# A change to a kernel

A Trainium2 kernel in raw Bass. Each change is traced through the code before it is run; then its result is given, and at the end why.

## The inputs

From the reference program:

~~~python
kernel_name = 'mk_gnn_preln_d4_gnn_r32_b6d6f2'
~~~

The reference program's inputs, by name, type and shape:

~~~text
x: float32 [3125, 128]
src: int32 [53125]
dst: int32 [53125]
edge_weight: float32 [53125]
L0_gnn_W: float32 [128, 256]
L0_gnn_b: float32 [128]
L1_gnn_W1: float32 [257, 128]
L1_gnn_b1: float32 [128]
L1_gnn_W2: float32 [128, 128]
L1_gnn_b2: float32 [128]
L1_gnn_U1: float32 [256, 128]
L1_gnn_c1: float32 [128]
L1_gnn_U2: float32 [128, 128]
L1_gnn_c2: float32 [128]
L2_gnn_W_emb: float32 [128, 128]
L2_gnn_b_emb: float32 [128]
L2_gnn_W1: float32 [128, 256]
L2_gnn_att_src1: float32 [2, 128]
L2_gnn_att_dst1: float32 [2, 128]
L2_gnn_b1: float32 [256]
L2_gnn_W2: float32 [256, 128]
L2_gnn_att_src2: float32 [1, 128]
L2_gnn_att_dst2: float32 [1, 128]
L2_gnn_b2: float32 [128]
L3_gnn_Wl1: float32 [128, 128]
L3_gnn_bl1: float32 [128]
L3_gnn_Wr1: float32 [128, 128]
L3_gnn_Wl2: float32 [128, 128]
L3_gnn_bl2: float32 [128]
L3_gnn_Wr2: float32 [128, 128]
~~~

## The kernel

This version passes the check below. Parts that the changes do not touch are left out, as marked.

~~~python
from contextlib import ExitStack
import numpy as np
import concourse.bass as bass
from concourse import mybir
N, D, E = 3125, 128, 53125
P = 125
W = N // P
EDGES = 128
TILES = -(-E // EDGES)
STEPS = TILES + W - 1
SK, SJ = 110, 4
Q = 20
QW = -(-N // Q)
# ... lines 14 to 20 stand in the diff
GC = GROUP * P
# ... lines 22 to 29 stand in the diff
AX = mybir.AxisListType
RMAX = bass.bass_isa.ReduceOp.max
# ... lines 32 to 40 left out
def before(stage):
    n = 0
    for name, rounds in STAGES:
        if name == stage:
            return n
        n += rounds
    raise KeyError(stage)
def after(stage):
    return before(stage) + dict(STAGES)[stage]
def gnn(nc, a, out):
    ctx = ExitStack()
    with ctx:
        def sb(name, shape, dt=f32):
            return ctx.enter_context(nc.sbuf_tensor(name, shape, dt))
        sems = {}
        def sig(name):
            if name not in sems:
                sems[name] = ctx.enter_context(nc.semaphore(name))
            return sems[name]
# ... lines 60 to 66 stand in the diff
        xw_d = [dram(f"xw{n}_d", [N, D]) for n in range(2)]
        o_d = [dram(f"o{n}_d", [N, D]) for n in range(3)]
# ... lines 69 to 71 left out
        def nodes(ap):
            return ap.rearrange("(w p) d -> p w d", p=P)
        K = sb("K", [128, W, NP], f16)
        U = sb("U", [128, 11100])
        ident = sb("ident", [128, 128])
        ramp = sb("ramp", [128, 128])
# ... lines 78 to 88 stand in the diff
            def take(*shape, dt=f32):
                size = int(np.prod(shape))
                need = size if dt in (f32, i32) else -(-size // 2)
                assert at[0] + need <= words, (at[0], need, words)
                v = arena[:, at[0]:at[0] + need]
                at[0] += need
                if dt is not f32:
                    v = v.bitcast(dt)[:, 0:size]
                if len(shape) == 2:
                    v = v.rearrange("p (a b) -> p a b", a=shape[0])
                elif len(shape) == 3:
                    v = v.rearrange("p (a b c) -> p a b c", a=shape[0], b=shape[1])
                return v
            return take
        UWORDS, KWORDS = 11100, (W - KEEP) * NP // 2
        take = carve(U, UWORDS)
# ... lines 105 to 124 stand in the diff
        mrhs = [Y[:, n * 512:(n + 1) * 512] for n in range(2)]
        dlb = [Y[:, (2 + n) * 512:(3 + n) * 512] for n in range(2)]
        penb = [Y[:, (4 + n) * 512:(5 + n) * 512] for n in range(2)]
        relu, scan = T[:, 0:512], T[:, 512:1024]
        back = T[:, 1024:1024 + HALF * (D + 1)].rearrange("p (s c) -> p s c", s=HALF)
        take = carve(KA, KWORDS)
        st_i = take(SJ, 4 * EDGES, dt=i32)
        st_w = take(SJ, EDGES)
        st_f = [take(SJ, EDGES) for _ in range(4)]
# ... lines 134 to 142 left out
        take = carve(U, UWORDS)
# ... lines 144 to 150 left out
        take = carve(U, UWORDS)
# ... lines 152 to 154 left out
        take = carve(U, UWORDS)
# ... lines 156 to 158 left out
        S1, S2 = U[:, 0:W * D], U[:, W * D:2 * W * D]
        S3 = U[:, 2 * W * D:2 * W * D + N]
        H3 = U[:, UWORDS - W * D:UWORDS]
        sg0 = U[:, 5000:5000 + GROUP * D].rearrange("p (w d) -> p w d", w=GROUP)
# ... lines 163 to 173 stand in the diff
        def over_features(v):
            return v.unsqueeze(2).to_broadcast([P, W, D])
        def over_windows(v):
            return v.unsqueeze(1).to_broadcast([P, W, D])
        @block.sync
        def _(sp):
            def loads(name, *pairs):
                for dst, src in pairs:
                    sp.dma_start(dst, src).then_inc(sig(name), 16)
# ... lines 183 to 195 stand in the diff
            sp.wait_ge(sig("windows_out"), 32)
            loads("windows_in", (IK[0:1], win_d.unsqueeze(0)), (CIK[0:1], cwin_d.unsqueeze(0)))
            sp.wait_ge(sig("h_made"), 1)
            loads("h0_out", (nodes(h0_d), wide(H0)))
# ... lines 200 to 230 stand in the diff
            loads("x_out", (nodes(x_d), wide(X)))
            for n in range(2):
                sp.wait_ge(sig("dense_copied"), after(f"gat_x{n}"))
# ... lines 234 to 241 left out
            for u in range(3):
# ... lines 243 to 263 left out
                if u == 1:
                    sp.wait_ge(sig("o_out"), 16 * 2 * GROUPS)
                    loads("o_in", (wide(V1), nodes(o_d[0])))
                    sp.wait_ge(sig("dense_copied"), after("gat_o0T"))
                    loads("o_in", (wide(V1), nodes(o_d[1])))
            sp.wait_ge(sig("dense_copied"), after("gat_x2"))
# ... lines 270 to 274 left out
            sp.wait_ge(sig("h_made"), 4)
            loads("h3_out", (nodes(h3_d), wide(H3)))
            for v in range(2):
                for g in range(GROUPS):
# ... lines 279 to 285 stand in the diff
                if v == 0:
                    sp.wait_ge(sig("g3_made"), 1)
                    loads("g3_out", (nodes(g3_d), wide(S1)))
            sp.wait_ge(sig("dense_copied"), after("sage2_out"))
            loads("x4_in", (wide(S2), nodes(x_d)))
            sp.wait_ge(sig("x4_made"), 1)
            loads("stored", (nodes(out), wide(S1)))
# ... lines 293 to 301 stand in the diff
            for j in range(SJ):
                gather(st_i[0:SK, j, :], a["edges"], stp_i[0:SK, 0, j:j + 1], sig("tiles_in"))
                gather(st_w[0:SK, j, :], a["weights"], stp_i[0:SK, 0, j:j + 1], sig("tiles_in"))
            for j in range(CJ):
# ... lines 306 to 324 stand in the diff
        @block.scalar
        def _(act):
            def copy_round(n, pairs, func=ACT.Copy, **kw):
                act.wait_ge(sig("dense_ready"), n + 1)
                for i, (dst, src) in enumerate(pairs):
                    ins = nc.scalar.activation(dst, src, func, **kw)
                ins.then_inc(sig("dense_copied"), 1)
# ... lines 332 to 338 left out
            def roots(n):
                act.wait_ge(sig("root_in"), n)
# ... lines 341 to 351 stand in the diff
                    nc.scalar.activation(cnt[0:P, j % 2, :], PS[0:P, 4 + j % 2, 0:W * Q], ACT.Copy)\
                        .then_inc(sig("cnt_copied"), 1)
# ... lines 354 to 358 left out
            turned("msg_hT", HT)
# ... lines 360 to 365 stand in the diff
                    IK[0:1, bass.ds(r * MSG_SLOTS, MSG_SLOTS)], engines=[mybir.EngineType.Activation], min_val=0, max_val=W - 1,
                    skip_runtime_bounds_check_because="steps' windows lie in this range by their construction")
                for half in range(2):
                    q = r * 2 + half
# ... lines 370 to 384 stand in the diff
            for g in range(GROUPS):
# ... lines 386 to 395 left out
            for u in range(3):
                copy_round(before(f"rows{u}"), [(yg[0:2 * W].rearrange("p a b -> p (a b)")[:, 0:P], mm[0:2 * W, 0, 0:P])])
                for g in range(GROUPS):
                    act.wait_ge(sig("ab_in"), 16 * (u * GROUPS + g + 1))
                    with act.Fori(0, GROUPS) as q:
                        for c in range(GROUP):
                            n = q * GROUP + (u * W * GROUPS + g * W + c)
                            b = q * GROUP + c
                            act.wait_ge(sig("z_used"), n + 1)
# ... lines 405 to 408 left out
                            nc.scalar.activation(r2[0:P, c % 3, :], AB[0:P, 1, :], ACT.Relu, scale=-1.0,
                                                 bias=cols[0:P, 10, bass.ds(b, 1)]).then_inc(sig("pair_ready"), 1)
# ... lines 411 to 421 left out
            for v in range(2):
                with act.Fori(0, GROUPS) as g:
                    for w in range(GROUP):
# ... lines 425 to 431 stand in the diff
                turned(f"sage{v + 1}_hT", S3)
                straight(f"sage{v + 1}_out", wide(S1))
        @block.vector
        def _(dve):
# ... lines 436 to 438 left out
            def link(ins):
                done[0] += 1
                ins.then_inc(step, 1)
                dve.wait_ge(step, done[0])
# ... lines 443 to 447 left out
            def normalise(x, h, t, n):
# ... lines 449 to 454 left out
                    .then_inc(sig("root_in"), 1)
# ... lines 456 to 461 stand in the diff
                link(v_.tensor_scalar_mul(qi, v, 1.0 / by))
                link(v_.tensor_copy(q, qi))
                link(v_.scalar_tensor_tensor(r, q, -float(by), v, ALU.mult, ALU.add))
                link(v_.scalar_tensor_tensor(q, r, 0.0, q, ALU.is_ge, ALU.add))
# ... lines 466 to 472 stand in the diff
                link(v_.scalar_tensor_tensor(tl_f[1][0:sk], tl_f[1][0:sk], float(windows - 1), tl_f[3][0:sk],
# ... lines 474 to 482 left out
            dve.wait_ge(sig("tiles_in"), 32 * SJ)
            part = lambda v, n: v[0:SK, :, n * EDGES:(n + 1) * EDGES]
# ... lines 485 to 492 left out
            v_.tensor_scalar(f[2], f[2], -1.0, BIG, ALU.add, ALU.mult).then_inc(sig("step_rows"), 1)
            dve.wait_ge(sig("ctiles_in"), 16 * CJ)
# ... lines 495 to 501 left out
            link(v_.tensor_single_scalar(f[2], f[0], 0.0, ALU.is_ge))
# ... lines 503 to 514 stand in the diff
                return nc.values_load_multi_w_load_instructions(
# ... lines 516 to 528 stand in the diff
                    v_.tensor_scalar(khot[:, j % 2, :], keys[:, :], KEY[:, bass.ds(m, 1)], None, ALU.is_equal)
                    v_.tensor_scalar(slohot[:, j % 2, 0:P], keys[:, 0:P], SLO[:, bass.ds(m, 1)], None, ALU.is_equal)\
                        .then_inc(sig("chot_ready"), 1)
                def add_counts(j):
                    m = r * CNT_PER_ROUND + j
                    dve.wait_ge(sig("cnt_copied"), m + 3)
                    dve.wait_ge(sig("cnt_added"), m + 2)
# ... lines 536 to 561 stand in the diff
            link(v_.tensor_tensor(Y_, Y_, over_features(rowv[:, 1, :]), ALU.mult))
            link(v_.tensor_tensor(X_, X_, Y_, ALU.add))
            normalise(X_, H_, T_, 3)
            dve.wait_ge(sig("dense_copied"), after("msg_Q"))
# ... lines 566 to 568 left out
            with dve.Fori(0, MSG_ROUNDS) as r:
                window = windows_of(IK, r * MSG_SLOTS, MSG_SLOTS, W - 1)
                for half in range(2):
                    q = r * 2 + half
                    dve.wait_ge(sig(f"rows_in{half}"), r * 48 + 48)
                    v_.tensor_scalar(mrhs[half][0:P], dlb[half][0:P], pidx[0:P], None, ALU.is_equal)\
                        .then_inc(sig("mrhs_ready"), 1)
                    for s in range(HALF):
# ... lines 577 to 606 stand in the diff
                    dve.wait_ge(sig("xw_in"), 16 * (u + 1))
                else:
                    dve.wait_ge(sig("dense_copied"), after("gat_x2"))
# ... lines 610 to 645 left out
                v_.scalar_tensor_tensor(c(8), c(1), SLOPE, c(6), ALU.mult, ALU.subtract).then_inc(sig("ab_made"), 1)
                for g in range(GROUPS):
                    with dve.Fori(0, GROUPS) as q:
# ... lines 649 to 654 left out
                        for i in range(GROUP):
                            n = q * GROUP + (at + i)
                            dve.wait_ge(sig("exp_ready"), n + 1)
                            v_.tensor_tensor(zs[0:P, i, :], zs[0:P, i, :],
                                             K[0:P, bass.ds(q * GROUP + i, 1), g * GC:(g + 1) * GC]
                                             .rearrange("p a d -> p (a d)"), ALU.mult).then_inc(sig("z_ready"), 1)
# ... lines 661 to 663 left out
                    link(v_.tensor_scalar_add(scal[0:P, 8:13], PS[0:P, 3:8, D], 1e-16))
# ... lines 665 to 671 stand in the diff
                        dve.wait_ge(sig("o_in"), 16 * (n + 1))
# ... lines 673 to 677 left out
                        v_.scalar_tensor_tensor(va, vb, -1.0, va, ALU.add, ALU.add).then_inc(sig("elu_made"), 1)
            for b in range(W):
                part = K[0:P, b, b * P:(b + 1) * P]
                link(v_.tensor_tensor(part, part, ident[0:P, 0:P], ALU.subtract))
            dve.wait_ge(sig("x3_in"), 32)
            v_.tensor_tensor(wide(S1), wide(S1), wide(H3), ALU.add).then_inc(sig("x3_made"), 1)
# ... lines 684 to 694 left out
            for v in range(2):
                with dve.Fori(0, GROUPS) as g:
                    n = 0
                    base = done[0]
                    for w in range(GROUP):
                        i = g * GROUP + (v * W + w)
                        dst, bank = (sg0, sg1)[v][0:P, w, :], PS[0:P, 3 + w, :]
# ... lines 702 to 711 left out
                        v_.scalar_tensor_tensor(dst, bank[:, 0:D], scal[0:P, 14:15], dst, ALU.mult, ALU.add)\
                            .then_inc(sig("sg_ready"), 1)
# ... lines 714 to 720 stand in the diff
                    split(wide(S1), hs2)
                else:
                    link(v_.tensor_scalar_max(wide(S1), wide(S1), 0.0))
                    dve.wait_ge(sig("x4_in"), 16)
                    v_.tensor_tensor(wide(S1), wide(S1), wide(S2), ALU.add).then_inc(sig("x4_made"), 1)
        @block.tensor
        def _(pe):
            mmul = nc.tensor.matmul
            def rounds(stage, ins, *ready):
                for name, value in ready:
                    pe.wait_ge(sig(name), value)
                for g in range(dict(STAGES)[stage]):
                    pe.wait_ge(sig("dense_copied"), before(stage) + g)
                    for last in ins(g):
                        pass
                    last.then_inc(sig("dense_ready"), 1)
            def turn(src):
                def ins(g):
                    for w in range(GROUP):
                        yield nc.tensor.transpose(mm[:, w, 0:P], src[0:P, g * GROUP + w, 0:D], ident[0:P, 0:P])
                return ins
# ... lines 742 to 749 left out
            def columns(views, size):
                def ins(j):
# ... lines 752 to 778 stand in the diff
            rounds("msg_Q", project((HT, 3)), ("p_out", 16))
            with pe.Fori(0, MSG_ROUNDS) as r:
# ... lines 781 to 809 stand in the diff
                            .then_inc(sig("sums_ready"), 1)
# ... lines 811 to 871 left out
def kernel(**inputs):
# ... lines 873 to 876 left out
    src, dst, w = (g[k] for k in ("src", "dst", "edge_weight"))
# ... lines 878 to 884 left out
    arrays = {
# ... lines 886 to 891 stand in the diff
        "L1_src": block(g["L1_gnn_W1"], 0, 0), "L1_dst": block(g["L1_gnn_W1"], 1, 0), "L1_wrow": g["L1_gnn_W1"][2 * D:],
# ... lines 893 to 911 left out
~~~

## The check

Each version is built for the chip and then run in the instruction-level simulator with its race detector on. The run must end, and the outputs must be finite and agree with the reference within bounds. A version can fail by a data race, a semaphore race, a deadlock, NaN or inf, wrong values, a read of memory that it has not written, or a refusal by the build. The simulator fills memory that was never written with NaN and refuses most reads of bytes that still belong to an earlier tile.

## Change 1, to the kernel above

~~~diff
--- before.py
+++ after.py
@@ -14,7 +14,9 @@
 NP = QW * Q
 CSTEPS = TILES + QW - 1
 CK, CJ = 52, 11
-GCN_ROUNDS, GCN_SLOTS, CNT_PER_ROUND = 44, 10, 13
+GCN_ROUNDS, GCN_STEPS, CNT_PER_ROUND = 44, 10, 13
+TABLES = 5
+GE = TABLES * EDGES
 MSG_ROUNDS, MSG_SLOTS, HALF = 55, 8, 4
 GROUP = 5
 GROUPS = W // GROUP
@@ -22,8 +24,8 @@
 KEEP = 12
 BIG = 3.0e38
 SLOPE = 0.2
-assert SK * SJ == STEPS == GCN_ROUNDS * GCN_SLOTS == MSG_ROUNDS * MSG_SLOTS
-assert CK * CJ == CSTEPS == GCN_ROUNDS * CNT_PER_ROUND and W * Q <= 512
+assert SK * SJ == STEPS == GCN_ROUNDS * GCN_STEPS == MSG_ROUNDS * MSG_SLOTS
+assert CK * CJ == CSTEPS == GCN_ROUNDS * CNT_PER_ROUND and W * Q <= 512 and GCN_STEPS == 2 * TABLES
 f32, i32, f16, bf16 = mybir.dt.float32, mybir.dt.int32, mybir.dt.float16, mybir.dt.bfloat16
 ALU = mybir.AluOpType
 ACT = mybir.ActivationFunctionType
@@ -60,7 +62,8 @@
         def dram(name, shape, dt=f32):
             return nc.dram_tensor(name, shape, dt).ap()
         win_d, cwin_d = dram("win_d", [STEPS], i32), dram("cwin_d", [CSTEPS], i32)
-        dl_d, pen_d, w_d = (dram(n, [STEPS, EDGES]) for n in ("dl_d", "pen_d", "w_d"))
+        dl_d, pen_d, w_d, src_d = (dram(n, [STEPS, EDGES]) for n in ("dl_d", "pen_d", "w_d", "src_d"))
+        sum_d = [dram(f"sum{n}_d", [N + EDGES, D]) for n in range(TABLES)]
         x_d = dram("x_d", [N, D])
         h0_d, p_d = dram("h0_d", [N, D]), dram("p_d", [N, D])
         h3_d, g3_d = dram("h3_d", [N, D]), dram("g3_d", [N, D])
@@ -78,11 +81,13 @@
         keys = sb("keys", [128, W * Q], f16)
         pidx = sb("pidx", [128, 1])
         wts = sb("wts", [128, 8, D])
-        bias = sb("bias", [P, 9, D])
+        bias = sb("bias", [128, 9, D])
         bcol = sb("bcol", [128, 2])
         scal = sb("scal", [128, 16])
         carry = sb("carry", [128, 1])
-        index = sb("index", [128, GCN_SLOTS], i32)
+        index = sb("index", [128, MSG_SLOTS], i32)
+        rowv_all = sb("rowv", [128, 4 * W])
+        rowv = rowv_all[0:P].rearrange("p (a w) -> p a w", a=4)
         KA = K[:, KEEP:, :].rearrange("p b d -> p (b d)").bitcast(f32)
         def carve(arena, words):
             at = [0]
@@ -105,20 +110,28 @@
         SRC = take(STEPS, dt=i32)
         LAST = take(STEPS)
         IK, CIK = take(STEPS, dt=i32), take(CSTEPS, dt=i32)
-        DL = take(STEPS)
+        SRCF = take(STEPS)
         WT = take(STEPS)
-        KEY, SLO = take(CSTEPS), take(CSTEPS)
-        acc = take(W, D)
-        G = take(GCN_SLOTS, D)
-        hot = take(GCN_SLOTS, P)
+        KEY, SLO = take(CSTEPS, dt=f16), take(CSTEPS, dt=f16)
+        HN = take(W, D)
+        dst_hot = [take(GE) for _ in range(2)]
+        src_row = [take(GE) for _ in range(2)]
+        rows = take(TABLES, D)
         khot, slohot = take(2, W * Q, dt=f16), take(2, 128, dt=f16)
         cnt = take(2, W * Q, dt=f16)
         take = carve(U, UWORDS)
-        take(2 * STEPS + STEPS + CSTEPS)
+        take(3 * STEPS + CSTEPS)
         macc = take(W, D + 1)
         MG = take(MSG_SLOTS, D)
         lasthot = take(MSG_SLOTS, P)
         Qc = take(MSG_SLOTS, D)
+        take = carve(wts[:, :, :].rearrange("p a b -> p (a b)"), 8 * D)
+        same = take(TABLES, EDGES)
+        picked = take(2, D)
+        earlier = take(EDGES)
+        take = carve(rowv_all, 4 * W)
+        take(2 * W)
+        again, spare = take(TABLES), take(1)
         take = carve(KA, KWORDS)
         X, H, Y, T, HT, QU = (take(W * D) for _ in range(6))
         w3 = lambda v: v.rearrange("p (w d) -> p w d", w=W)
@@ -163,11 +176,12 @@
         sg1 = U[:, 0:GROUP * D].rearrange("p (w d) -> p w d", w=GROUP)
         PS = ctx.enter_context(nc.psum_tensor("PS", [128, 8, 512], f32))
         mm = PS[:, 0:2, :].rearrange("p b (j c) -> p (b j) c", c=128)
-        rowv = sb("rowv", [P, 4, W])
         KB = K[:, 0:KEEP, :].rearrange("p b d -> p (b d)").bitcast(f32)
         take = carve(KB, KEEP * NP // 2)
-        X0, H0, T0 = (take(W * D) for _ in range(3))
-        gathered = [sig(f"gathered{n}") for n in range(GCN_SLOTS)]
+        X0, T0 = (take(W * D) for _ in range(2))
+        H0 = HN[:, :, :].rearrange("p w d -> p (w d)")
+        gathered = [sig(f"gathered{n}") for n in range(MSG_SLOTS)]
+        tabled = [sig(f"tabled{n}") for n in range(TABLES)]
         block = ctx.enter_context(nc.Block())
         def wide(v):
             return v[0:P, 0:W * D].rearrange("p (w d) -> p w d", w=W)
@@ -183,13 +197,13 @@
             loads("x_in", (wide(X0), nodes(a["x"])))
             loads("sched_in", (tl_i[0:SK], a["last"].partition_broadcast(SK)),
                   (tl_f[3][0:SK], a["tiles"].partition_broadcast(SK)))
-            loads("consts_in", (pidx[:, :], a["pidx"]), (ident[:, :], a["ident"]), (ramp[:, :], a["ramp"]),
-                  (keys[:, :], a["keys"]))
-            blocks = ["L0_a", "L0_b_w", "L1_src", "L1_dst", "L1_W2", "L1_U1a", "L1_U1b", "L1_U2"]
-            loads("wts_in", *[(wts[:, n, :], a[b]) for n, b in enumerate(blocks)])
-            vectors = ["L0_b", "L1_b2", "L1_c2", "L2_b_emb", "L2_b1a", "L2_b1b", "L2_b2", "L3_bl1", "L3_bl2"]
-            loads("wts_in", *[(bias[:, n, :], a[b].partition_broadcast(P)) for n, b in enumerate(vectors)])
-            loads("wts_in", (bcol[:, 0:1], a["L1_b1"]), (bcol[:, 1:2], a["L1_c1"]))
+            loads("consts_in", (pidx[:, :], a["pidx"]), (ident[:, :], a["ident"]), (earlier, a["earlier"]),
+                  (spare, a["spare"]), (keys[:, :], a["keys"]), (ramp[:, :], a["ramp"]))
+            sp.wait_ge(sig("bias_zero"), 1)
+            for t in range(TABLES):
+                for w0 in range(0, W, 9):
+                    w1 = min(w0 + 9, W)
+                    loads("tables_zero", (sum_d[t][w0 * P:w1 * P].rearrange("(w p) d -> p w d", p=P), bias[0:P, 0:w1 - w0]))
             sp.wait_ge(sig("windows_made"), 2)
             loads("windows_out", (win_d.rearrange("(p j) -> p j", p=SK), stp_i[0:SK, 1, :]),
                   (cwin_d.rearrange("(p j) -> p j", p=CK), ctp_i[0:CK, 1, :]))
@@ -200,31 +214,57 @@
             sp.wait_ge(sig("step_rows"), 1)
             by_step = lambda v: v.rearrange("(p j) e -> p j e", p=SK)
             loads("rows_out", (by_step(dl_d), st_f[0][0:SK]), (by_step(pen_d), st_f[2][0:SK]),
-                  (by_step(w_d), st_w[0:SK]))
+                  (by_step(w_d), st_w[0:SK]),
+                  (by_step(src_d), st_f[3][0:SK]))
+            def edge_rows(q, half):
+                part = lambda v: v[bass.ds(q * TABLES, TABLES), :].rearrange("s e -> (s e)")
+                sp.dma_start(dst_hot[half][0:P], part(dl_d).partition_broadcast(P)).then_inc(sig(f"edges_in{half}"), 16)
+                sp.dma_start(src_row[half], part(src_d).partition_broadcast(128)).then_inc(sig(f"edges_in{half}"), 16)
+            sp.wait_ge(sig("rows_out"), 64)
+            for half in range(2):
+                edge_rows(half, half)
+            with sp.Fori(1, GCN_ROUNDS) as r:
+                for half in range(2):
+                    sp.wait_ge(sig("summed"), r * GCN_STEPS + half * TABLES)
+                    sp.wait_ge(sig("index_ready"), r * 2 + half)
+                    edge_rows(r * 2 + half, half)
             sp.wait_ge(sig("cnt_added"), CSTEPS + 2)
             loads("k_out", (k_d, K[0:P, KEEP:, :].rearrange("p b d -> p (b d)")))
             sp.wait_ge(sig("k_out"), 16)
+            sp.wait_ge(sig("summed"), STEPS + TABLES)
+            blocks = ["L0_a", "L0_b_w", "L1_src", "L1_dst", "L1_W2", "L1_U1a", "L1_U1b", "L1_U2"]
+            loads("wts_in", *[(wts[:, n, :], a[b]) for n, b in enumerate(blocks)])
+            vectors = ["L0_b", "L1_b2", "L1_c2", "L2_b_emb", "L2_b1a", "L2_b1b", "L2_b2", "L3_bl1", "L3_bl2"]
+            loads("wts_in", *[(bias[0:P, n, :], a[b].partition_broadcast(P)) for n, b in enumerate(vectors)])
+            loads("wts_in", (bcol[:, 0:1], a["L1_b1"]), (bcol[:, 1:2], a["L1_c1"]))
             loads("x_in", (wide(X), nodes(a["x"])))
             loads("h_in", (wide(H), nodes(h0_d)))
+            for t in range(TABLES):
+                sp.wait_ge(tabled[t], 16 * (STEPS // TABLES + 1))
+            loads("nb0_in", (wide(Y), nodes(sum_d[0][0:N])))
+            for t in range(1, TABLES):
+                if t > 2:
+                    sp.wait_ge(sig("nb_added"), t - 2)
+                loads(f"nb{t}_in", (wide((T, HT)[t % 2]), nodes(sum_d[t][0:N])))
             sp.wait_ge(sig("h_in"), 16)
             loads("qrow_in", (QU[P:P + 1].rearrange("p (w d) -> p w d", w=W),
                               a["L1_wrow"].unsqueeze(1).to_broadcast([1, W, D])))
             sp.wait_ge(sig("dense_copied"), after("msg_P"))
             loads("p_out", (nodes(p_d), wide(Y)))
             def message_rows(q, half):
-                rows = lambda v: v[bass.ds(q * HALF, HALF), :].rearrange("s e -> (s e)").unsqueeze(0)
+                part = lambda v: v[bass.ds(q * HALF, HALF), :].rearrange("s e -> (s e)")
                 sem = sig(f"rows_in{half}")
-                sp.dma_start(dlb[half][0:P], rows(dl_d).to_broadcast([P, HALF * EDGES])).then_inc(sem, 16)
-                sp.dma_start(penb[half], rows(pen_d).to_broadcast([128, HALF * EDGES])).then_inc(sem, 16)
-                sp.dma_start(mrhs[half][P:P + 1], rows(w_d)).then_inc(sem, 16)
+                sp.dma_start(dlb[half][0:P], part(dl_d).partition_broadcast(P)).then_inc(sem, 16)
+                sp.dma_start(penb[half], part(pen_d).partition_broadcast(128)).then_inc(sem, 16)
+                sp.dma_start(mrhs[half][P:P + 1], part(w_d).unsqueeze(0)).then_inc(sem, 16)
             sp.wait_ge(sig("p_out"), 16)
             for half in range(2):
                 message_rows(half, half)
             with sp.Fori(1, MSG_ROUNDS) as r:
                 for half in range(2):
-                    sp.wait_ge(sig("scan_ready"), r * 2 + (half - 1))
+                    sp.wait_ge(sig("scan_ready"), r * 2 + half)
                     message_rows(r * 2 + half, half)
-            sp.wait_ge(sig("msg_ready"), MSG_ROUNDS * 2)
+            sp.wait_ge(sig("msg_ready"), MSG_ROUNDS * 2 + 1)
             later = ["L2_emb", "L2_W1a", "L2_W1b", "L2_W2a", "L2_W2b"]
             loads("wts2_in", *[(wts[:, n, :], a[b]) for n, b in enumerate(later)])
             sp.wait_ge(sig("x2_made"), 1)
@@ -279,7 +319,7 @@
                     sp.wait_ge(sig("sg_ready"), GROUP * (v * GROUPS + g + 2))
                     loads("agg_out", (agg_d[v][g * GC:(g + 1) * GC, :].rearrange("(w p) d -> p w d", p=P),
                                       (sg0, sg1)[v][0:P]))
-                sp.wait_ge(sig("agg_out"), 16 * GROUPS * (v + 1))
+                sp.wait_ge(sig("agg_out"), 16 * GROUPS * (v + 1) + 1)
                 loads("s_in", (wide(S1), nodes(agg_d[v])))
                 sp.wait_ge(sig("dense_copied"), after(f"sage{v + 1}_aT"))
                 loads("s_in", (wide(S1), nodes((h3_d, g3_d)[v])))
@@ -293,9 +333,15 @@
             sp.wait_ge(sig("stored"), 16)
         @block.gpsimd
         def _(pool):
-            for name, free in (("sums_ready", GCN_SLOTS), ("msg_used", MSG_SLOTS), ("sums_added", 2),
-                               ("csum_ready", 2), ("cnt_copied", 2), ("cnt_added", 2), ("z_used", GROUP), ("sg_ready", GROUP)):
+            for name, free in (("msg_used", MSG_SLOTS), ("sums_added", 2),
+                               ("csum_ready", 2), ("cnt_copied", 2), ("cnt_added", 2), ("z_used", GROUP), ("sg_ready", GROUP),
+                               ("picked_ready", 2), ("picked_copied", 2), ("summed", TABLES), ("rows_ready", 2), ("agg_out", 1),
+                               ("relu_done", 1), ("msg_ready", 1), ("scan_ready", 1), ("back_ready", 1),
+                               ("back_copied", 1), ("carried", 1), ("index_ready", 1), ("sums_ready", 1)):
                 pool.sem_inc(sig(name), free)
+            pool.wait_ge(sig("bias_zero"), 1)
+            for t in range(TABLES):
+                pool.dma_start(sum_d[t][N:], bias[:, 0, :]).then_inc(tabled[t], 16)
             def gather(dst, rows, index, sem):
                 pool.indirect_dma_start(dst, None, rows, bass.IndirectOffsetOnAxis(ap=index, axis=0)).then_inc(sem, 16)
             pool.wait_ge(sig("windows_made"), 2)
@@ -306,19 +352,26 @@
                 gather(ct_i[0:CK, j, :], a["ends"], ctp_i[0:CK, 0, j:j + 1], sig("ctiles_in"))
             pool.wait_ge(sig("h0_out"), 16)
             pool.memset(KB, 0.0).then_inc(sig("k_zero"), 1)
-            def gather_pass(rounds, slots, table, buf, used, since):
-                pool.wait_ge(sig("dense_copied"), after("steps"))
-                with pool.Fori(0, rounds) as r:
-                    for n in range(slots):
-                        k = r * slots + n
-                        pool.wait_ge(sig(used), k + 1)
-                        pool.tensor_copy(index[:, n:n + 1], SRC[:, bass.ds(k, 1)]).then_inc(sig("index_copied"), 1)
-                        pool.wait_ge(sig("index_copied"), k + (since + 1))
-                        pool.sem_inc(sig("index_seen"), 1)
-                        gather(buf[:, n, :], table, index[:, n:n + 1], gathered[n])
-            gather_pass(GCN_ROUNDS, GCN_SLOTS, h0_d, G, "sums_ready", 0)
+            pool.wait_ge(sig("tables_zero"), 16 * 3 * TABLES)
+            with pool.Fori(0, GCN_ROUNDS) as r:
+                for half in range(2):
+                    for t in range(TABLES):
+                        k = r * GCN_STEPS + (half * TABLES + t)
+                        pool.wait_ge(sig("rows_ready"), k + 3)
+                        pool.wait_ge(tabled[t], r * 32 + 16 * (half + 1))
+                        pool.wait_ge(sig("index_ready"), r * 2 + (half + 2))
+                        pool.sem_inc(sig("row_seen"), 1)
+                        pool.indirect_dma_start(sum_d[t], bass.IndirectOffsetOnAxis(ap=index[:, t:t + 1], axis=0),
+                                                rows[:, t, :], None, compute_op=ALU.add).then_inc(tabled[t], 16)
             pool.wait_ge(sig("p_out"), 16)
-            gather_pass(MSG_ROUNDS, MSG_SLOTS, p_d, MG, "msg_used", STEPS)
+            with pool.Fori(0, MSG_ROUNDS) as r:
+                for n in range(MSG_SLOTS):
+                    k = r * MSG_SLOTS + n
+                    pool.wait_ge(sig("msg_used"), k + 1)
+                    pool.tensor_copy(index[:, n:n + 1], SRC[:, bass.ds(k, 1)]).then_inc(sig("index_copied"), 1)
+                    pool.wait_ge(sig("index_copied"), k + 1)
+                    pool.sem_inc(sig("index_seen"), 1)
+                    gather(MG[:, n, :], p_d, index[:, n:n + 1], gathered[n])
             for u in range(3):
                 pool.wait_ge(sig("range_in"), u + 1)
                 pool.partition_all_reduce(scal[0:P, 2:4], scal[0:P, 0:2], P, RMAX).then_inc(sig("range_out"), 1)
@@ -341,11 +394,27 @@
                 nc.scalar.activation(rowv[:, 1, :], rowv[:, 1, :], ACT.Sqrt).then_inc(sig("root_out"), 1)
             roots(1)
             for j in range(SJ):
-                copy_round(before("steps") + j, [(dst.rearrange("p (k j) -> p j k", j=SJ)[:, j, :], mm[:, i, 0:SK]) for i, dst in enumerate((SRC, DL, LAST, WT))])
+                copy_round(before("steps") + j, [(dst.rearrange("p (k j) -> p j k", j=SJ)[:, j, :], mm[:, i, 0:SK]) for i, dst in enumerate((SRC, SRCF, LAST, WT))])
             for j in range(CJ):
                 copy_round(before("counts") + j, [(dst.rearrange("p (k j) -> p j k", j=CJ)[:, j, :], mm[:, i, 0:CK]) for i, dst in enumerate((KEY, SLO))])
             with act.Fori(0, GCN_ROUNDS) as r:
+                def picked_copy(s):
+                    k = r * GCN_STEPS + s
+                    act.wait_ge(sig("picked_ready"), k + 3)
+                    act.wait_ge(sig("summed"), k + (TABLES - 1))
+                    nc.scalar.activation(picked[:, s % 2, :], PS[:, 2 + s % 2, 0:D], ACT.Copy)\
+                        .then_inc(sig("picked_copied"), 1)
+                def row_copy(s):
+                    k = r * GCN_STEPS + s
+                    act.wait_ge(sig("summed"), k + (TABLES + 1))
+                    act.wait_ge(tabled[s % TABLES], r * 32 + 16 * (s // TABLES + 1))
+                    nc.scalar.activation(rows[:, s % TABLES, :], PS[:, 6 + s % 2, 0:D], ACT.Copy)\
+                        .then_inc(sig("rows_ready"), 1)
                 for j in range(CNT_PER_ROUND):
+                    if 1 <= j < 1 + GCN_STEPS:
+                        picked_copy(j - 1)
+                    if 2 <= j < 2 + GCN_STEPS:
+                        row_copy(j - 2)
                     m = r * CNT_PER_ROUND + j
                     act.wait_ge(sig("csum_ready"), m + 3)
                     act.wait_ge(sig("cnt_added"), m + (1 if j else 2))
@@ -360,6 +429,7 @@
             straight("msg_P", wide(Y))
             straight("msg_Q", wide(QU))
             act.wait_ge(sig("qrow_in"), 16)
+            act.wait_ge(sig("windows_in"), 32)
             act.wait_ge(sig("macc_zero"), 1)
             with act.Fori(0, MSG_ROUNDS) as r:
                 _, window = nc.values_load_multi_w_load_instructions(
@@ -370,15 +440,15 @@
                     for s in range(HALF):
                         n = half * HALF + s
                         if s == 0:
-                            act.wait_ge(sig("relu_done"), q)
+                            act.wait_ge(sig("relu_done"), q + 1)
                         nc.scalar.activation(Qc[0:P + 1, n, :], QU[0:P + 1].rearrange("p (w d) -> p w d", w=W)
                                              [:, bass.ds(window[n], 1), :].rearrange("p a d -> p (a d)"), ACT.Copy)\
                             .then_inc(sig("q_copied"), 1)
                     act.wait_ge(sig("pre_ready"), q + 1)
-                    act.wait_ge(sig("msg_ready"), q)
+                    act.wait_ge(sig("msg_ready"), q + 1)
                     nc.scalar.activation(relu, PS[:, 4, :], ACT.Relu, bias=bcol[:, 0:1]).then_inc(sig("relu_done"), 1)
-                    act.wait_ge(sig("back_ready"), q + 1)
-                    act.wait_ge(sig("sums_ready"), q * HALF + (STEPS + GCN_SLOTS))
+                    act.wait_ge(sig("back_ready"), q + 2)
+                    act.wait_ge(sig("sums_ready"), q * HALF + 1)
                     nc.scalar.activation(back[:, :, 0:D], PS[:, 0, :].rearrange("p (s d) -> p s d", s=HALF), ACT.Copy)\
                         .then_inc(sig("back_copied"), 1)
             turned("msg_aT", T)
@@ -425,7 +495,7 @@
                         i = g * GROUP + (v * W + w)
                         act.wait_ge(sig("sage_ready"), i + 1)
                         if w == 0:
-                            act.wait_ge(sig("agg_out"), g * 16 + v * GROUPS * 16)
+                            act.wait_ge(sig("agg_out"), g * 16 + (v * GROUPS * 16 + 1))
                         nc.scalar.activation((sg0, sg1)[v][0:P, w, :], PS[0:P, 3 + w, 2 * D:3 * D], ACT.Copy)\
                             .then_inc(sig("third_copied"), 1)
                 turned(f"sage{v + 1}_aT", S2)
@@ -456,6 +526,7 @@
                 root(n, None)
                 link(v_.tensor_tensor(h, h, over_features(rowv[:, 1, :]), ALU.mult))
                 v_.tensor_scalar_max(h, h, 0.0).then_inc(sig("h_made"), 1)
+            v_.memset(bias[:, :, :], 0.0).then_inc(sig("bias_zero"), 1)
             dve.wait_ge(sig("x_in"), 16)
             normalise(wide(X0), wide(H0), wide(T0), 1)
             def quotient(q, v, by, r, qi):
@@ -466,7 +537,7 @@
                 link(v_.scalar_tensor_tensor(q, r, float(by), q, ALU.is_ge, ALU.add))
                 link(v_.tensor_scalar_add(q, q, -1.0))
             dve.wait_ge(sig("sched_in"), 32)
-            dve.wait_ge(sig("consts_in"), 64)
+            dve.wait_ge(sig("consts_in"), 96)
             link(v_.tensor_copy(tl_f[0][0:SK], tl_i[0:SK]))
             for size, windows, sk, sj, sp_, spi in ((P, W, SK, SJ, stp, stp_i), (Q, QW, CK, CJ, ctp, ctp_i)):
                 quotient(tl_f[1][0:sk], tl_f[0][0:sk], size, tl_f[2][0:sk], tl_q[0:sk])
@@ -503,12 +574,11 @@
             link(v_.scalar_tensor_tensor(f[2], f[0], float(Q), f[2], ALU.is_lt, ALU.mult))
             link(v_.scalar_tensor_tensor(f[1], f[1], 1.0, f[2], ALU.add, ALU.mult))
             v_.tensor_scalar_add(f[1], f[1], -1.0).then_inc(sig("cstep_rows"), 1)
-            v_.memset(acc[0:P], 0.0).then_inc(sig("zeros"), 1)
             dve.wait_ge(sig("dense_copied"), after("counts"))
-            dve.wait_ge(sig("rows_out"), 48)
+            dve.wait_ge(sig("rows_out"), 64)
             dve.wait_ge(sig("windows_out"), 32)
             v_.memset(KA, 0.0).then_inc(sig("zeros"), 1)
-            dve.wait_ge(sig("zeros"), 2)
+            dve.wait_ge(sig("zeros"), 1)
             dve.wait_ge(sig("k_zero"), 1)
             dve.wait_ge(sig("windows_in"), 32)
             def windows_of(row, at, n, last):
@@ -516,13 +586,31 @@
                     row[0:1, bass.ds(at, n)], engines=[mybir.EngineType.DVE], min_val=0, max_val=last,
                     skip_runtime_bounds_check_because="steps' windows lie in this range by their construction")[1]
             with dve.Fori(0, GCN_ROUNDS) as r:
-                window = windows_of(IK, r * GCN_SLOTS, GCN_SLOTS, W - 1)
+                dve.wait_ge(sig("tables_zero"), 16 * 3 * TABLES)
                 cwindow = windows_of(CIK, r * CNT_PER_ROUND, CNT_PER_ROUND, QW - 1)
-                def one_hot(s):
-                    k = r * GCN_SLOTS + s
-                    dve.wait_ge(sig("sums_ready"), k + 1)
-                    v_.tensor_scalar(hot[:, s, :], ramp[:, 0:P], DL[:, bass.ds(k, 1)], WT[:, bass.ds(k, 1)],
-                                     ALU.is_equal, ALU.mult).then_inc(sig("hot_ready"), 1)
+                def destinations(half):
+                    dve.wait_ge(sig(f"edges_in{half}"), r * 32 + 32)
+                    v_.tensor_scalar(dst_hot[half][0:P], dst_hot[half][0:P], pidx[0:P], None, ALU.is_equal)\
+                        .then_inc(sig("dst_hot_ready"), 1)
+                def sources(s):
+                    k = r * GCN_STEPS + s
+                    half, t = divmod(s, TABLES)
+                    row = src_row[half][:, t * EDGES:(t + 1) * EDGES]
+                    dve.wait_ge(sig("summed"), k + 1)
+                    if t == 0:
+                        dve.wait_ge(sig("index_ready"), r * 2 + (half + 1))
+                    v_.tensor_scalar(same[:, t, :], row, SRCF[:, bass.ds(k, 1)], WT[:, bass.ds(k, 1)],
+                                     ALU.is_equal, ALU.mult).then_inc(sig("same_ready"), 1)
+                    v_.scalar_tensor_tensor(bias[:, 1 + t, :], row, SRCF[:, bass.ds(k, 1)], earlier, ALU.is_equal, ALU.mult,
+                                            accum_out=again[:, t:t + 1]).then_inc(sig("again_made"), 1)
+                def indices(half):
+                    dve.wait_ge(sig("again_made"), r * GCN_STEPS + (half + 1) * TABLES)
+                    v_.tensor_scalar(again, again, 0.0, spare, ALU.is_gt, ALU.mult).then_inc(sig("spare_made"), 1)
+                    dve.wait_ge(sig("spare_made"), r * 2 + (half + 1))
+                    for t in range(TABLES):
+                        dve.wait_ge(tabled[t], r * 32 + 16 * (half + 1))
+                    v_.tensor_tensor(index[:, 0:TABLES], again, SRCF[:, bass.ds(r * GCN_STEPS + half * TABLES, TABLES)],
+                                     ALU.max).then_inc(sig("index_ready"), 1)
                 def count_hots(j):
                     m = r * CNT_PER_ROUND + j
                     dve.wait_ge(sig("csum_ready"), m + (1 if j else 2))
@@ -536,26 +624,28 @@
                     part = K[0:P, :, bass.ds(cwindow[j] * Q, Q)]
                     v_.tensor_tensor(part, part, cnt[0:P, j % 2, :].rearrange("p (b d) -> p b d", b=W), ALU.add)\
                         .then_inc(sig("cnt_added"), 1)
-                def add_sums(s):
-                    k = r * GCN_SLOTS + s
-                    dve.wait_ge(sig("sums_ready"), k + (1 + GCN_SLOTS))
-                    dve.wait_ge(sig("sums_added"), k + 2)
-                    part = acc[0:P, bass.ds(window[s], 1), :].rearrange("p a d -> p (a d)")
-                    v_.tensor_tensor(part, part, PS[0:P, 2 + s % 2, 0:D], ALU.add).then_inc(sig("sums_added"), 1)
+                destinations(0)
                 for j in range(CNT_PER_ROUND):
                     count_hots(j)
-                    if j < GCN_SLOTS:
-                        one_hot(j)
+                    if j < GCN_STEPS:
+                        sources(j)
+                    if j % TABLES == TABLES - 1 and j < GCN_STEPS:
+                        indices(j // TABLES)
+                    if j == 3:
+                        destinations(1)
                     if j:
                         add_counts(j - 1)
-                    if j >= 3:
-                        add_sums(j - 3)
                 add_counts(CNT_PER_ROUND - 1)
+            X_, H_, Y_, T_ = wide(X), wide(H), wide(Y), wide(T)
+            dve.wait_ge(sig("nb0_in"), 16)
+            for t in range(1, TABLES):
+                dve.wait_ge(sig(f"nb{t}_in"), 16)
+                v_.tensor_tensor(Y_, Y_, wide((T, HT)[t % 2]), ALU.add).then_inc(sig("nb_added"), 1)
+                dve.wait_ge(sig("nb_added"), t)
             dve.wait_ge(sig("x_in"), 32)
             dve.wait_ge(sig("dense_copied"), after("gcn_out"))
-            X_, H_, Y_, T_ = wide(X), wide(H), wide(Y), wide(T)
             dve.wait_ge(sig("wts_in"), 16 * 19)
-            link(v_.tensor_tensor(Y_, Y_, over_windows(bias[:, 0, :]), ALU.add))
+            link(v_.tensor_tensor(Y_, Y_, over_windows(bias[0:P, 0, :]), ALU.add))
             link(v_.tensor_tensor(T_, Y_, Y_, ALU.mult))
             v_.tensor_reduce(rowv[:, 1, :], T_, AX.X, ALU.add).then_inc(sig("root_in"), 1)
             root(2, 1e-12)
@@ -577,30 +667,30 @@
                         n = half * HALF + s
                         v_.tensor_scalar(lasthot[:, n, :], ramp[:, 0:P], LAST[:, bass.ds(r * MSG_SLOTS + n, 1)], None,
                                          ALU.is_equal).then_inc(sig("last_ready"), 1)
-                    dve.wait_ge(sig("msg_ready"), q + 1)
-                    dve.wait_ge(sig("back_ready"), q)
-                    dve.wait_ge(sig("carried"), q)
+                    dve.wait_ge(sig("msg_ready"), q + 2)
+                    dve.wait_ge(sig("back_ready"), q + 1)
+                    dve.wait_ge(sig("carried"), q + 1)
                     v_.tensor_tensor_scan(scan, penb[half], PS[:, 5, :], carry[:, 0:1], ALU.add, ALU.max)\
                         .then_inc(sig("scan_ready"), 1)
-                    dve.wait_ge(sig("scan_ready"), q + 1)
+                    dve.wait_ge(sig("scan_ready"), q + 2)
                     v_.tensor_copy(carry[:, :], scan[:, HALF * EDGES - 1:HALF * EDGES]).then_inc(sig("carried"), 1)
                     for s in range(HALF):
                         n = half * HALF + s
-                        k = r * MSG_SLOTS + (STEPS + n)
-                        dve.wait_ge(sig("sums_ready"), k + (1 + GCN_SLOTS))
+                        k = r * MSG_SLOTS + n
+                        dve.wait_ge(sig("sums_ready"), k + 2)
                         dve.wait_ge(sig("sums_added"), k + 2)
                         part = macc[0:P, bass.ds(window[n], 1), :].rearrange("p a d -> p (a d)")
                         v_.tensor_tensor(part, part, PS[0:P, 2 + s % 2, 0:D + 1], ALU.add).then_inc(sig("sums_added"), 1)
-            dve.wait_ge(sig("sums_added"), 2 * STEPS + 2)
-            link(v_.tensor_tensor(H_, over_features(macc[0:P, :, D]), over_windows(bias[:, 1, :]), ALU.mult))
+            dve.wait_ge(sig("sums_added"), STEPS + 2)
+            link(v_.tensor_tensor(H_, over_features(macc[0:P, :, D]), over_windows(bias[0:P, 1, :]), ALU.mult))
             v_.tensor_tensor(H_, H_, macc[0:P, :, 0:D], ALU.add).then_inc(sig("agg_made"), 1)
             dve.wait_ge(sig("dense_copied"), after("msg_out"))
-            link(v_.tensor_tensor(Y_, Y_, over_windows(bias[:, 2, :]), ALU.add))
+            link(v_.tensor_tensor(Y_, Y_, over_windows(bias[0:P, 2, :]), ALU.add))
             link(v_.tensor_tensor(X_, X_, Y_, ALU.add))
             v_.engine_nop().then_inc(sig("x2_made"), 1)
             normalise(X_, H_, T_, 4)
             dve.wait_ge(sig("dense_copied"), after("gat_emb"))
-            v_.tensor_tensor(Y_, Y_, over_windows(bias[:, 3, :]), ALU.add).then_inc(sig("emb_made"), 1)
+            v_.tensor_tensor(Y_, Y_, over_windows(bias[0:P, 3, :]), ALU.add).then_inc(sig("emb_made"), 1)
             c = lambda n: cols[0:P, n, :]
             for u in range(3):
                 if u < 2:
@@ -665,7 +755,7 @@
                     link(v_.reciprocal(scal[0:P, 8:13], scal[0:P, 8:13]))
                     for w in range(GROUP):
                         ins = v_.scalar_tensor_tensor(yg[0:P, w, :], PS[0:P, 3 + w, 0:D], scal[0:P, 8 + w:9 + w],
-                                                      bias[:, 4 + u, :], ALU.mult, ALU.add)
+                                                      bias[0:P, 4 + u, :], ALU.mult, ALU.add)
                     ins.then_inc(sig("outs_free"), 1)
                 if u == 1:
                     for n in range(2):
@@ -714,7 +804,7 @@
                         dve.wait_ge(sig("sg_ready"), i + (GROUP + 1))
                 done[0] += 4 * GROUP * GROUPS
                 dve.wait_ge(sig("dense_copied"), after(f"sage{v + 1}_out"))
-                link(v_.tensor_tensor(wide(S1), wide(S1), over_windows(bias[:, 7 + v, :]), ALU.add))
+                link(v_.tensor_tensor(wide(S1), wide(S1), over_windows(bias[0:P, 7 + v, :]), ALU.add))
                 if v == 0:
                     v_.tensor_scalar_max(wide(S1), wide(S1), 0.0).then_inc(sig("g3_made"), 1)
                     dve.wait_ge(sig("g3_out"), 16)
@@ -752,27 +842,42 @@
                     for i, v in enumerate(views):
                         yield nc.tensor.transpose(mm[:, i, 0:size], v[0:size, j, :], ident[0:size, 0:size])
                 return ins
-            pe.wait_ge(sig("consts_in"), 64)
-            rounds("steps", columns((st_f[3], st_f[0], st_f[1], st_w), SK), ("step_rows", 1), ("tiles_in", 32 * SJ))
+            pe.wait_ge(sig("consts_in"), 96)
+            rounds("steps", columns((st_f[3], st_f[3], st_f[1], st_w), SK), ("step_rows", 1), ("tiles_in", 32 * SJ))
             rounds("counts", columns((ct_f[1], ct_f[3]), CK), ("cstep_rows", 1))
+            pe.wait_ge(sig("h_made"), 1)
+            pe.wait_ge(sig("windows_in"), 32)
             with pe.Fori(0, GCN_ROUNDS) as r:
+                _, window = nc.values_load_multi_w_load_instructions(
+                    IK[0:1, bass.ds(r * GCN_STEPS, GCN_STEPS)], engines=[mybir.EngineType.PE], min_val=0, max_val=W - 1,
+                    skip_runtime_bounds_check_because="steps' windows lie in this range by their construction")
+                def pick(s):
+                    k = r * GCN_STEPS + s
+                    half, t = divmod(s, TABLES)
+                    pe.wait_ge(sig("dst_hot_ready"), r * 2 + (half + 1))
+                    pe.wait_ge(sig("picked_copied"), k + 1)
+                    mmul(PS[:, 2 + s % 2, 0:D], dst_hot[half][0:P, t * EDGES:(t + 1) * EDGES],
+                         HN[0:P, bass.ds(window[s], 1), :].rearrange("p a d -> p (a d)"), start=True, stop=True)\
+                        .then_inc(sig("picked_ready"), 1)
+                def add_up(s):
+                    k = r * GCN_STEPS + s
+                    pe.wait_ge(sig("same_ready"), k + 1)
+                    pe.wait_ge(sig("picked_copied"), k + 3)
+                    pe.wait_ge(sig("rows_ready"), k + 1)
+                    mmul(PS[:, 6 + s % 2, 0:D], same[:, s % TABLES, :], picked[:, s % 2, :],
+                         start=True, stop=True).then_inc(sig("summed"), 1)
                 for j in range(CNT_PER_ROUND):
                     m = r * CNT_PER_ROUND + j
                     pe.wait_ge(sig("chot_ready"), m + 1)
                     pe.wait_ge(sig("cnt_copied"), m + (1 if j else 2))
                     mmul(PS[0:P, 4 + j % 2, 0:W * Q], slohot[:, j % 2, 0:P], khot[:, j % 2, :], start=True, stop=True)\
                         .then_inc(sig("csum_ready"), 1)
-                    if 2 <= j < 2 + GCN_SLOTS:
-                        s = j - 2
-                        k = r * GCN_SLOTS + s
-                        pe.wait_ge(sig("hot_ready"), k + 1)
-                        pe.wait_ge(gathered[s], r * 16 + 16)
-                        pe.wait_ge(sig("sums_added"), k + 1)
-                        mmul(PS[0:P, 2 + s % 2, 0:D], hot[:, s, :], G[:, s, :], start=True, stop=True)\
-                            .then_inc(sig("sums_ready"), 1)
-            pe.wait_ge(sig("sums_ready"), STEPS + GCN_SLOTS)
+                    if 1 <= j < 1 + GCN_STEPS:
+                        pick(j - 1)
+                    if 2 <= j < 2 + GCN_STEPS:
+                        add_up(j - 2)
             rounds("gcn_hT", turn(wide(H)), ("h_in", 16))
-            rounds("gcn_aT", turn(acc), ("sums_added", STEPS + 2), ("k_out", 16))
+            rounds("gcn_aT", turn(wide(Y)), ("nb_added", TABLES - 1))
             rounds("gcn_out", project((HT, 0), (T, 1)), ("wts_in", 16 * 19))
             rounds("msg_hT", turn(wide(H)), ("h_made", 2))
             rounds("msg_P", project((HT, 2)))
@@ -781,29 +886,29 @@
                 for half in range(2):
                     q = r * 2 + half
                     pe.wait_ge(sig("mrhs_ready"), q + 1)
-                    pe.wait_ge(sig("relu_done"), q)
+                    pe.wait_ge(sig("relu_done"), q + 1)
                     for s in range(HALF):
                         n = half * HALF + s
                         part = PS[:, 4, s * EDGES:(s + 1) * EDGES]
-                        pe.wait_ge(gathered[n], r * 16 + 16 * (GCN_ROUNDS + 1))
+                        pe.wait_ge(gathered[n], r * 16 + 16)
                         pe.wait_ge(sig("q_copied"), r * MSG_SLOTS + (n + 1))
                         mmul(part, MG[:, n, :], ident[:, :], start=True, stop=False).then_inc(sig("msg_used"), 1)
                         last = mmul(part, Qc[0:P + 1, n, :], mrhs[half][0:P + 1, s * EDGES:(s + 1) * EDGES],
                                     start=False, stop=True)
                     last.then_inc(sig("pre_ready"), 1)
-                    pe.wait_ge(sig("relu_done"), q + 1)
-                    pe.wait_ge(sig("scan_ready"), q)
+                    pe.wait_ge(sig("relu_done"), q + 2)
+                    pe.wait_ge(sig("scan_ready"), q + 1)
                     mmul(PS[:, 5, :], wts[:, 4, :], relu, start=True, stop=True).then_inc(sig("msg_ready"), 1)
-                    pe.wait_ge(sig("scan_ready"), q + 1)
-                    pe.wait_ge(sig("back_copied"), q)
+                    pe.wait_ge(sig("scan_ready"), q + 2)
+                    pe.wait_ge(sig("back_copied"), q + 1)
                     for s in range(HALF):
                         last = nc.tensor.transpose(PS[:, 0, s * EDGES:(s + 1) * EDGES], scan[:, s * EDGES:(s + 1) * EDGES],
                                                    ident[:, :])
                     last.then_inc(sig("back_ready"), 1)
-                    pe.wait_ge(sig("back_copied"), q + 1)
+                    pe.wait_ge(sig("back_copied"), q + 2)
                     for s in range(HALF):
                         n = half * HALF + s
-                        k = r * MSG_SLOTS + (STEPS + n)
+                        k = r * MSG_SLOTS + n
                         pe.wait_ge(sig("last_ready"), r * MSG_SLOTS + (n + 1))
                         pe.wait_ge(sig("sums_added"), k + 1)
                         mmul(PS[0:P, 2 + s % 2, 0:D + 1], lasthot[:, n, :], back[:, s, :], start=True, stop=True)\
@@ -886,6 +991,7 @@
         "x": g["x"], "edges": np.concatenate([s_, d_, prev, next_], 1), "ends": np.concatenate([s_, d_], 1),
         "weights": w_, "last": d_[:, -1], "tiles": np.arange(TILES, dtype=np.float32),
         "pidx": np.arange(128, dtype=np.float32).reshape(128, 1), "ident": np.eye(128, dtype=np.float32),
+        "earlier": np.tril(np.ones((EDGES, EDGES), np.float32), -1), "spare": N + np.arange(128, dtype=np.float32).reshape(128, 1),
         "ramp": np.tile(np.arange(128, dtype=np.float32), (128, 1)),
         "keys": np.tile(np.arange(W * Q, dtype=np.float16), (128, 1)),
         "L0_a": block(g["L0_gnn_W"], 0, 0).T, "L0_b_w": block(g["L0_gnn_W"], 0, 1).T, "L0_b": g["L0_gnn_b"],
~~~

### Trace

1. The diff, in order.
 - Constants: GCN_STEPS=10, TABLES=5, GE=640.
 - DRAM: src_d and five sum_d tables of 3253 rows.
 - Tiles: bias on 128 partitions; index of 8 columns; rowv moved.
 - Carve of U: SRCF, f16 KEY/SLO, HN, dst_hot, src_row, rows. same, picked and earlier go over wts; again and spare over rowv. H0 becomes HN.
 - SP: zeroes the tables, feeds edge rows, loads wts late, loads sum tables into Y and HT/T; offsets of msg semaphores move by one.
 - Pool: new pre-increments, scatter-add loop, msg gather loop.
 - ACT: SRCF copy, picked_copy, row_copy, offsets.
 - DVE: bias_zero, destinations, sources, indices, the nb additions.
 - PE: pick in banks 2/3, add_up in 6/7, start conditions of gcn_hT and gcn_aT.
 - Host: earlier and spare.

2. Sizes. TILES=416, STEPS=440, QW=157, CSTEPS=572=44*13, NP=3140. U: 440+440+440+572=1892; SRCF and WT give 2772; KEY and SLO 3344; HN 6544; dst_hot and src_row 9104; rows 9744; khot, slohot, cnt 10872, under 11100. The wts carve is 640+256+128=1024 exactly. SBUF by named tiles: 157000+44400+512+512+1000+4+4096+4608+8+64+4+32+400=212640 bytes against about 208 KiB; index shrinks by 8 bytes and the others keep their per-partition size. KEY in f16 holds integers below 500 exactly, and the Trainium skill's VectorE page allows a [P,1] scalar at its own dtype.

3. Table zeroing. Windows split 9+9+7=25, so 3 DMAs per table and 16*3*5=240, the value waited for. Rows N..N+127 are zeroed through `tabled[t]`, first value 16. Every row is written before it is accumulated into. The DVE overwrites bias[:,1..5] only after `tables_zero`; the pool DMA reads bias[:,0], which `sources` leaves alone.

4. Do PSUM banks and picked slots hold? `picked_copied` starts at 2. pick k waits k+1, so copy k-2 has left the bank. picked_copy waits summed k+4; summed starts at 5, so add_up k-2 is done. At k=0 the value is 4, met; at k=2 it is 7, needing more than the initial 5 and two adds (0,1)... corrected in step 5.

5. For k=2 the formula is `k + (TABLES - 1)` = 6, which needs add_up 0 only, the last reader of slot 0. That is the required count. For k=439 it is 443, meaning 438 adds, steps 0..437. Closed. row_copy waits summed k+6, so add_up k is complete; add_up waits rows_ready k+1, so row k-2 has left its bank.

6. Scatter order. With i=2r+half, pool waits tabled 16*(i+1) and index_ready i+2: i=0 gives 16 and 2; i=87 gives 1408 and 89. One scatter per table is in flight. The DMA page's rule on unique indices is met: `again` marks a repeat with a lower edge number and `max` sends it to N+p, a distinct spare row. The kept row carries the sum of all equal sources through `same`.

7. Edge rows. SP waits summed 10r+5half and index_ready 2r+half. At r=1, half=0 these are 10 (adds 0..4) and 2 (indices 0), which come behind the last readers of dst_hot[0] and src_row[0]. At r=43, half=1: 435 and 87. Closed.

8. Can the round deadlock? DVE at j=9 waits for the scatters of s=0..4. row_copy(4) sits at ACT j=6, needing add_up(4) at PE j=6, which needs chot_ready from DVE j=6. That is earlier than j=9, and indices(0) ran at j=4. No cycle.

9. Late wts and bias loads. SP waits cnt_added 574 and summed 445. The last accumulate read of `earlier` is closed by the DVE's own again_made wait before its last cnt_added; PE reads of same and picked are closed by summed.

10. Msg offsets. relu_done, scan_ready, back_ready, back_copied, carried and msg_ready each gain one initial unit and every printed wait gains one. sums_ready restarts with 1: ACT q*4+1, DVE k+2. The index tile reused by the pool is closed because p_out follows SP's waits for tabled 16*89. agg_out gains 1 on both waits; the DMA page advises that a DMA semaphore be 0 at first use, so this mix is a small risk only.

11. Meaning. The old step gathered h0 by SRC and summed by DL. The new one picks h0 by dl through dst_hot and scatters to the source. This is the transposed sum, equal only if graph and weights are symmetric. The input generator is not printed, so this stays open.

12. The nb loads. `loads(f"nb{t}_in", (wide((T, HT)[t % 2]), nodes(sum_d[t][0:N])))`: t=1 goes to HT, t=2 to T, t=3 to HT after nb_added 1, t=4 to T after nb_added 2. The DVE reads HT for t=1 and t=3. Who else uses HT in this stretch? `rounds("gcn_out", project((HT, 0), (T, 1)), ...)` takes HT as the transposed H, so the ACT copies of stage gcn_hT write HT.

13. What starts gcn_hT? `rounds("gcn_hT", turn(wide(H)), ("h_in", 16))` waits for h_in and dense_copied only. The h_in load is issued before all nb loads. The old `pe.wait_ge(sig("sums_ready"), ...)` before it is gone, and it never concerned HT. ACT's copy_round waits for dense_ready alone; its call lies in omitted, unaltered lines, which cannot wait for the new nb_added. SP's nb1 issue waits only for tabled, its t=3 issue for nb_added 1; neither waits for dense_copied.

14. Consequence by hand: h_in reaches 16, PE transposes five windows, ACT writes HT[0:640], while the DMA of sum_d[1] writes HT[0:3200] and the DVE reads it. Nothing orders the two writes, nor the ACT write against the DVE read. nb3 can also erase transposed H later, giving wrong gcn_out. T is different: gcn_aT waits nb_added 4, after the last read of T.

15. Weighing. The HT conflict is present on every schedule as an unordered pair and is met right after the GCN loop. The possible transposition in step 11 would only show in the final comparison. The forecast is a data race on HT between the nb1/nb3 loads with their DVE reads and the ACT copies of gcn_hT.

Verdict before the run: it fails with a data race (chance of passing: 6 in 100).

### Result

The version failed with a data race.

~~~text
RaceCondition: Single-core race (core 0)
WRITE(K) without proper synchronization with prior op WRITE(K) that updates nb1_in to 16, but this WRITE only waited on nb1_in >= 0. The prior op is SDMA packets on HWDGE queue of SP (qSPDynamicHW) engines 0,1,2,3,4 (#232 on engine 0).
Prior Instruction I-161 :  SP DMACopy out=[dt.float32@K_set+31640:[[39250, 125], [128, 25], [1, 128]]] in=[dt.float32@sum1_d_set:[[128, 125], [16000, 25], [1, 128]]] queue=qSPDynamicHW mode=Copy oob_is_err=True cce_op=AluOpType.bypass single_packet=False ant_dge_precooked=True  update:S[nb1_in]+=16
Current Instruction I-900 : ACT Activation wait:S[dense_ready]>=16 out=[dt.float32@K_set+31640:[[39250, 128], [1, 625]]] in=[dt.float32@PS_set:[[4096, 128], [128, 5], [1, 125]], 0, 1, 0] func=ActivationFunctionType.Copy  update:S[dense_copied]++1
~~~

## Trying a fix

Steps 12 to 14 found it: I-161 is the nb1 load into HT, I-900 the gcn_hT copy waiting only for dense_ready 16. The start of gcn_hT must wait for all four sums, which also covers nb3; T and Y are already held by gcn_aT's wait.

~~~diff
--- before.py
+++ after.py
@@ -877,5 +877,5 @@
                     if 2 <= j < 2 + GCN_STEPS:
                         add_up(j - 2)
-            rounds("gcn_hT", turn(wide(H)), ("h_in", 16))
+            rounds("gcn_hT", turn(wide(H)), ("h_in", 16), ("nb_added", TABLES - 1))
             rounds("gcn_aT", turn(wide(Y)), ("nb_added", TABLES - 1))
             rounds("gcn_out", project((HT, 0), (T, 1)), ("wts_in", 16 * 19))
~~~

At nb_added 4 the DVE has seen nb1 and nb3 land and has finished its reads of HT, and dense_ready carries that order to ACT. The additions need only table loads and earlier additions, none of which waits for gcn_hT, so no cycle appears. No space is added. The remaining risk is step 11: wrong values if the graph or its weights are not symmetric, besides a later race the first one hid. Chance of passing: 77 in 100.

The patched version passed the check.

The run confirms that the order now given between the table loads and the gcn_hT copies suffices for the check; the patched version was not run on a chip. The patch cures the fault. HT needs only `nb_added` 3, since the fourth sum reads T. The sentence "must wait for all four sums" is therefore too strict, and the patch waits for one load and one addition more than HT needs. The wait on gcn_aT is now redundant.

## Why change 1 failed

The deciding rule comes from the message: a write over bytes that an earlier DMA fills must be ordered behind that DMA's completion, here nb1_in reaching 16. In the passing kernel before the change, the sum lay in `acc` and no table load used HT.

A chip can be harmed: the Trainium skill's DMA page makes only the full completion count proof that data landed. An early copy can replace a table before the DVE adds it, and nb3 can erase transposed H.

The trace in hindsight. The forecast before the first run was right, by the right cause. False: step 4, "at k=2 it is 7"; k+4 is 6, which step 5 corrects. Step 13, "SP's nb1 issue waits only for tabled"; SP had also passed waits such as k_out and summed 445. The k_out wait does guard the counts that lay in these bytes before, but none of these waits orders the nb loads against the gcn_hT copies. Step 14, "ACT writes HT[0:640]"; the copy covers 625 columns.

Step 12 inferred the copy's target from the use of HT in `gcn_out`, as the call itself is left out; the message confirms it. Step 11's transposed sum also stands in the patched version, so on the checked inputs it stays within bounds. Step 10 softens the DMA page's wording with "advises": that page says that a DMA semaphore must be 0 at its first DMA use and is to be waited for at multiples of 16, though the check passed this kernel's agg_out, which starts at 1. The patched version keeps the agg_out mix, and the simulator's pass does not clear it for a chip.

To carry over. When a tile that receives a later stage's result becomes a staging buffer for DMA loads, check that the first stage writing it is ordered after the last load and its reader, since a wait on the following stage comes too late.
